# A change to a kernel

A Trainium2 kernel in Tile for eight cores. Each change is traced through the code before it is run; then its result is given, and at the end why.

## The inputs

From the reference program:

~~~python
kernel_name = 'mk_flamingo_gated_d1_seqx_r4_ec1fc5'
~~~

The reference program's inputs, by name, type and shape, before any split over the cores:

~~~text
x: bfloat16 [32, 256, 256]
ctx_1024: bfloat16 [32, 77, 256]
g_xattn: bfloat16 [1]
g_ffn: bfloat16 [1]
L0_xattn_ln_g: bfloat16 [256]
L0_xattn_ln_b: bfloat16 [256]
L0_xattn_w_in: bfloat16 [1024, 256]
L0_xattn_wp_w1: bfloat16 [128, 256]
L0_xattn_wp_b1: bfloat16 [128]
L0_xattn_wp_ln_g: bfloat16 [128]
L0_xattn_wp_ln_b: bfloat16 [128]
L0_xattn_wp_w2: bfloat16 [3, 128]
L0_xattn_wp_b2: bfloat16 [3]
L0_xattn_w_out: bfloat16 [256, 1024]
L0_xattn_b_out: bfloat16 [256]
L0_ffn_Wq: bfloat16 [256, 256]
L0_ffn_Wk: bfloat16 [256, 256]
L0_ffn_Wv: bfloat16 [256, 256]
L0_ffn_Wo: bfloat16 [256, 256]
L0_ffn_Wff: bfloat16 [256, 256]
~~~

## The kernel

This version passes the check below.

~~~python
import contextlib
import numpy as np
import concourse.bass as bass
from concourse import mybir
from concourse.libnrt import (
    PhysicalAddress,
    get_dma_mask_from_physical,
    logical_to_physical_core_id,
)
BF = mybir.dt.bfloat16
F32 = mybir.dt.float32
I32 = mybir.dt.int32
ALU = mybir.AluOpType
ACT = mybir.ActivationFunctionType
AX = mybir.AxisListType
NB = 4
M = 77
H = 8
NTOK = 8192.0
NCTX = 32.0 * 77.0
CH = ("core_a", "core_b", "hbm")
def input_shard_spec():
    return {
        "x": (CH, None, None),
        "ctx_1024": (CH, None, None),
    }
def _const_table():
    t = np.zeros((128, 400), np.float32)
    eye = np.eye(128, dtype=np.float32)
    t[:, 0:128] = eye
    t[:, 128:256] = eye - 1.0 / 128.0
    t[:, 256:384] = 1.0 - eye
    p = np.arange(128)
    odd = (p // 16) % 2
    t[:, 388] = 1.0
    t[:, 390] = (1 - odd) / 16.0
    t[:, 391] = odd / 16.0
    t[:, 392] = p % 32 == 16
    t[:, 393] = p % 32 == 0
    t[:, 394] = 1 - odd
    t[:, 395] = odd
    t[77, 387] = 1.0
    t[:, 388] = 1.0
    return t
def _send_to_rank0(tc, cc, dst_of_rank, src, sem, acquire):
    for arm in tc.SwitchCoreId([mybir.EngineType.Pool], n=256):
        rank = arm.logical % 8
        if rank == 0:
            cc.wait_inc(sem, acquire[1], acquire=[acquire[0]])
            continue
        root = logical_to_physical_core_id(
            arm.logical - rank, arm.node_id_4 & 1, trn_type="TRN2"
        )
        pa = PhysicalAddress.from_phys(root, node_id=arm.node_id_4)
        mask = get_dma_mask_from_physical(arm.pa.phys, root)
        engines = [e for e in range(16) if mask >> e & 1][:8]
        cc.remote_dma(
            dst_of_rank(rank),
            src,
            remote_sem=sem,
            pid=pa.pnc,
            routing_id=arm.pa.rid,
            dma_engine_mask=sum(1 << e for e in engines),
        )
def kernel(tc, ins, outs):
    nc = tc.nc
    V, S, G, T = nc.vector, nc.scalar, nc.gpsimd, nc.tensor
    out = outs[0]
    x, ctx = ins["x"], ins["ctx_1024"]
    table = nc.inline_tensor(_const_table(), name="ctab")
    with contextlib.ExitStack() as es:
        cp = es.enter_context(tc.sbuf_pool(name="const", bufs=1))
        wk = es.enter_context(tc.sbuf_pool(name="work", bufs=2))
        psA = es.enter_context(tc.psum_pool(name="psA", bufs=2))
        psB = es.enter_context(tc.psum_pool(name="psB", bufs=4))
        dr = es.enter_context(tc.tile_pool(name="dr", bufs=1, space=bass.MemoryType.DRAM))
        def big():
            return psA.tile([128, 1024], F32, name="big")
        def mm():
            return psB.tile([128, 512], F32, name="mm")
        def st():
            return mm()
        def q4(name, shape, dt=BF):
            return wk.tile(shape, dt, name=name, tag="q4", bufs=14)
        gat = cp.tile([128, NB, 8, 512], BF, name="gat")
        g8 = cp.tile([128, 8, 2, 260], BF, name="g8")
        cc = es.enter_context(
            tc.collective(
                replica_groups=[list(range(8))],
                shared_outs=[gat[:], g8[:]],
                sems=1 + NB,
            )
        )
        pid = nc.sync.partition_id()
        xs = cp.tile([128, NB, 2, 256], BF, name="xs")
        ctab = cp.tile([128, 400], F32, name="ctabs")
        gb = cp.tile([128, 2, 256], BF, name="gb")
        cx = cp.tile([M, NB, 256], BF, name="cx")
        nc.sync.dma_start(out=xs[:, 0:2], in_=x[0:2].rearrange("b (p j) d -> p b j d", j=2))
        nc.scalar.dma_start(out=xs[:, 2:4], in_=x[2:4].rearrange("b (p j) d -> p b j d", j=2))
        nc.sync.dma_start(out=cx[:], in_=ctx.rearrange("b m d -> m b d"))
        nc.scalar.dma_start(out=gb[:, 0, :], in_=ins["L0_xattn_ln_g"][:].partition_broadcast(128))
        nc.scalar.dma_start(out=gb[:, 1, :], in_=ins["L0_xattn_ln_b"][:].partition_broadcast(128))
        nc.sync.dma_start(out=ctab[:], in_=table[:, :])
        win = q4("win", [128, H, 256])
        nc.sync.dma_start(out=win[:], in_=ins["L0_xattn_w_in"].rearrange("(h d) k -> d h k", h=H))
        wout = q4("wout", [128, 2, 1024])
        nc.sync.dma_start(out=wout[:], in_=ins["L0_xattn_w_out"].rearrange("(o p) k -> p o k", o=2))
        gg = cp.tile([128, 2], BF, name="gg")
        G.dma_start(out=gg[:, 0:1], in_=ins["g_xattn"][:].partition_broadcast(128))
        G.dma_start(out=gg[:, 1:2], in_=ins["g_ffn"][:].partition_broadcast(128))
        w1 = cp.tile([128, 256], BF, name="w1")
        nc.sync.dma_start(out=w1[:], in_=ins["L0_xattn_wp_w1"][:, :])
        wqkv = cp.tile([128, 3, 2, 256], BF, name="wqkv")
        for i, n in enumerate(("Wq", "Wk", "Wv")):
            nc.sync.dma_start(out=wqkv[:, i], in_=ins["L0_ffn_" + n].rearrange("(k p) c -> p k c", k=2))
        wof = cp.tile([128, 2, 512], BF, name="wof")
        nc.sync.dma_start(out=wof[:, :, 0:256], in_=ins["L0_ffn_Wo"].rearrange("(k p) c -> p k c", k=2))
        wff = cp.tile([128, 2, 256], BF, name="wff")
        nc.sync.dma_start(out=wff[:], in_=ins["L0_ffn_Wff"].rearrange("(k p) c -> p k c", k=2))
        wpr = cp.tile([8, 3, 128], BF, name="wpr")
        for i, n in enumerate(("wp_b1", "wp_ln_g", "wp_ln_b")):
            nc.sync.dma_start(out=wpr[:, i], in_=ins["L0_xattn_" + n][:].partition_broadcast(8))
        w2 = cp.tile([8, 3, 128], BF, name="w2")
        nc.sync.dma_start(out=w2[:], in_=ins["L0_xattn_wp_w2"][:, :].partition_broadcast(8))
        b2 = cp.tile([8, 3], BF, name="b2")
        nc.sync.dma_start(out=b2[:], in_=ins["L0_xattn_wp_b2"][:].partition_broadcast(8))
        bo = cp.tile([128, 256], BF, name="bo")
        nc.sync.dma_start(out=bo[:], in_=ins["L0_xattn_b_out"][:].partition_broadcast(128))
        cpow = cp.tile([128, 2, 32], F32, name="cpow")
        V.memset(cpow[:, 0], -0.5)
        V.memset(cpow[:, 1], 0.5)
        ones_b = cp.tile([128, 1], BF, name="ones_b")
        V.memset(ones_b[:], 1.0)
        mean_b = cp.tile([128, 1], BF, name="mean_b")
        V.memset(mean_b[:], 1.0 / 128.0)
        ones8 = cp.tile([8, 128], F32, name="ones8")
        V.memset(ones8[:], 1.0)
        y = cp.tile([128, NB * 2, 258], BF, name="y")
        G.memset(y[:, :, 256:258], 1.0)
        pay = cp.tile([128, 2, 260], BF, name="pay")
        G.memset(pay[:], 0.0)
        tg = cp.tile([128, 2], F32, name="tg")
        def rsqrt(o, i, col=0):
            p, n = o.shape[0], o.shape[1]
            G.tensor_tensor(o, i, cpow[0:p, col, 0:n], op=ALU.pow)
        def ln_stats(xin, ntile, rows, double, tagn):
            mv = wk.tile([128, 4, 2], F32, name="mv", tag=tagn + "mv")
            bs = wk.tile([128, 4, 6], F32, name="bs", tag=tagn + "bs")
            for t in range(ntile):
                V.bn_stats(bs[0:rows, t], xin[:, t, :])
            for t in range(ntile):
                V.bn_aggr(mv[0:rows, t], bs[0:rows, t])
            rs = wk.tile([128, 4], F32, name="rs", tag=tagn + "rs")
            vv = wk.tile([128, 4], F32, name="vv", tag=tagn + "vv")
            if double:
                V.tensor_scalar(vv[0:rows, 0:ntile], mv[0:rows, 0:ntile, 1], 1.0 + 1e-5, 1e-10, op0=ALU.mult, op1=ALU.add)
            else:
                V.tensor_scalar(vv[0:rows, 0:ntile], mv[0:rows, 0:ntile, 1], 1e-5, None, op0=ALU.add)
            rsqrt(rs[0:rows, 0:ntile], vv[0:rows, 0:ntile])
            return mv, rs
        def ln_apply(o, xin, ntile, rows, mv, rs):
            for t in range(ntile):
                V.tensor_scalar(o[:, t, :], xin[:, t, :], mv[0:rows, t, 0:1], rs[0:rows, t : t + 1], op0=ALU.subtract, op1=ALU.mult)
        def ln_apply_act(o, xin, ntile, rows, mv, rs, tagn):
            nb = wk.tile([128, 4], F32, name="nb", tag=tagn + "nb")
            V.scalar_tensor_tensor(nb[0:rows, 0:ntile], mv[0:rows, 0:ntile, 0], -1.0, rs[0:rows, 0:ntile], op0=ALU.mult, op1=ALU.mult)
            for t in range(ntile):
                S.activation(o[:, t, :], xin[:, t, :], ACT.Identity, scale=rs[0:rows, t : t + 1], bias=nb[0:rows, t : t + 1])
        fill = cp.tile([128, 512], BF, name="fill")
        V.memset(fill[:], 0.0)
        def warm(p, n):
            for _ in range(n):
                T.matmul(p[:, 0:512], fill[:, 0:128], fill[:], start=True, stop=True)
        def keep(n, pool=mm):
            warm(pool(), n)
        cb = cp.tile([128, 384], BF, name="cb")
        G.tensor_copy(cb[:], ctab[:, 0:384])
        ident = cb[:, 0:128]
        tmat = cb[:, 0:256]
        offd = cb[:, 256:384]
        e77, ones_f = (ctab[:, c : c + 1] for c in (387, 388))
        qmask, qone, kmask = ([ctab[:, c + e : c + e + 1] for e in range(2)] for c in (390, 392, 394))
        S.activation(tg[:], gg[:], ACT.Tanh)
        xst = []
        for g in range(2):
            xg = xs[:, 2 * g : 2 * g + 2].rearrange("p b j d -> p (b j) d")
            xst.append((xg, ln_stats(xg, 4, 128, True, "l1")))
        wT = cp.tile([128, 2, H, 128], BF, name="wT")
        wcT = cp.tile([128, 2, H, 128], BF, name="wcT")
        wbar = cp.tile([128, 2, H], BF, name="wbar")
        def w_in_part(k, q):
            for c in range(2):
                h0 = 4 * q + 2 * c
                p = mm()
                for i in range(2):
                    T.matmul(p[:, i * 256 : i * 256 + 256], win[:, h0 + i, k * 128 : k * 128 + 128], tmat, start=True, stop=True)
                pv = p[:].rearrange("p (i c) -> p i c", i=2)
                S.copy(wT[:, k, h0 : h0 + 2], pv[:, :, 0:128])
                S.copy(wcT[:, k, h0 : h0 + 2], pv[:, :, 128:256])
        yh = [q4("yh", [128, 4, 256]) for g in range(2)]
        yc = cp.tile([M, NB, 256], BF, name="yc")
        ych = q4("ych", [M, NB, 256])
        cps = big()
        warm(cps, 16)
        def y_scale(g):
            yb = y[:, 4 * g : 4 * g + 4, 0:256]
            V.tensor_tensor(yh[g][:], yh[g][:], gb[:, 0:1, :].to_broadcast([128, 4, 256]), op=ALU.mult)
            V.tensor_tensor(yb, yh[g][:], gb[:, 1:2, :].to_broadcast([128, 4, 256]), op=ALU.add)
        def cov(g):
            for t in range(4 * g, 4 * g + 4):
                for mh in range(2):
                    T.matmul(cps[:, mh * 512 : mh * 512 + 257], y[:, t, mh * 128 : mh * 128 + 128], y[:, t, 0:257], start=(t == 0), stop=(t == 7))
        with tc.high_priority():
            ln_apply(yh[0], xst[0][0], 4, 128, *xst[0][1])
            ln_apply_act(yh[1], xst[1][0], 4, 128, *xst[1][1], "l1")
            y_scale(0)
            cov(0)
            y_scale(1)
            cov(1)
            cst = ln_stats(cx, NB, M, False, "lc")
            ln_apply_act(ych, cx, NB, M, *cst, "lc")
            V.tensor_tensor(ych[:], ych[:], gb[0:M, 0:1, :].to_broadcast([M, NB, 256]), op=ALU.mult)
            V.tensor_tensor(yc[:], ych[:], gb[0:M, 1:2, :].to_broadcast([M, NB, 256]), op=ALU.add)
            ps = st()
            for k in range(2):
                for b in range(NB):
                    T.matmul(ps[:, k : k + 1], yc[:, b, k * 128 : k * 128 + 128], ones_b[0:M], start=(b == 0), stop=(b == NB - 1))
            S.copy(pay[:, :, 0:257], cps[:].rearrange("p (a b) -> p a b", a=2)[:, :, 0:257])
            S.copy(pay[:, :, 257], ps[:, 0:2])
            inc = cc.remote_dma_broadcast_einops(
                g8[:].rearrange("p r a b -> p r (a b)"), pay[:].rearrange("p a b -> p (a b)"), remote_sem=cc.sems[0], repeat="R p f -> S p R f"
            )
            cc.wait_inc(cc.sems[0], inc, acquire=[g8[:]])
        w_in_part(0, 0)
        w_in_part(0, 1)
        w_in_part(1, 0)
        w_in_part(1, 1)
        ps = st()
        for k in range(2):
            for h in range(H):
                T.matmul(ps[:, k * 8 + h : k * 8 + h + 1], win[:, h, k * 128 : k * 128 + 128], mean_b[:], start=True, stop=True)
        S.copy(wbar[:].rearrange("p k h -> p (k h)"), ps[:, 0:16])
        def y_transposed(b):
            yT = wk.tile([128, 2, 256], BF, name="yT", bufs=4)
            p = psB.tile([128, 2, 256], BF, name="trp2", tag="mm")
            for k in range(2):
                for j in range(2):
                    T.transpose(p[:, k, j * 128 : j * 128 + 128], y[:, 2 * b + j, k * 128 : k * 128 + 128], ident)
            V.tensor_copy(yT[:], p[:])
            return yT
        yTs = [y_transposed(0), y_transposed(1)]
        ycT = cp.tile([128, 2, NB, M], BF, name="ycT")
        ycp = psB.tile([128, 2, NB, 128], BF, name="ycp", tag="mm")
        for b in range(NB):
            for k in range(2):
                T.transpose(ycp[:, k, b, 0:M], yc[:, b, k * 128 : k * 128 + 128], ident[0:M, 0:M])
        V.tensor_copy(ycT[:], ycp[:, :, :, 0:M])
        def stats_in(ps, rows, n, tagn):
            sq = wk.tile([128, 2, 32], F32, name="hsq", tag=tagn + "a")
            V.tensor_copy(sq[0:rows, :, 0:n], ps[0:rows, 0 : 2 * n].rearrange("p (a n) -> p a n", a=2))
            return sq
        def head_stats(sq, rows, n, rinv, ratio, tagn):
            nt = wk.tile([128, 3, 32], F32, name="nwt", tag=tagn + "c")
            y0, a, c = (nt[0:rows, k, 0:n] for k in range(3))
            i = sq[0:rows, 0, 0:n]
            t = wk.tile([128, 2, 32], F32, name="hst", tag=tagn + "b")
            t0, t1 = t[0:rows, 0, 0:n], t[0:rows, 1, 0:n]
            V.tensor_scalar(a.bitcast(I32), i.bitcast(I32), 1, None, op0=ALU.logical_shift_right)
            V.tensor_tensor(t0, sq[0:rows, 1, 0:n], sq[0:rows, 1, 0:n], op=ALU.mult)
            V.tensor_scalar(y0.bitcast(I32), a.bitcast(I32), -1, 0x5F3759DF, op0=ALU.mult, op1=ALU.add)
            V.scalar_tensor_tensor(t0, t0, -128.0, i, op0=ALU.mult, op1=ALU.add)
            V.scalar_tensor_tensor(a, y0, -0.5, y0, op0=ALU.mult, op1=ALU.mult)
            V.tensor_scalar(t0, t0, 1.0 / 127.0, 0.0, op0=ALU.mult, op1=ALU.max)
            V.tensor_tensor(c, a, i, op=ALU.mult)
            V.tensor_scalar(t1, t0, 1.0, None, op0=ALU.add)
            V.scalar_tensor_tensor(y0, c, 1.5, y0, op0=ALU.add, op1=ALU.mult)
            V.reciprocal(t1, t1)
            V.scalar_tensor_tensor(a, y0, -0.5, y0, op0=ALU.mult, op1=ALU.mult)
            V.tensor_scalar(t0, t0, 1.0, 2.0, op0=ALU.min, op1=ALU.mult)
            V.tensor_tensor(c, a, i, op=ALU.mult)
            V.tensor_tensor(ratio, t0, t1, op=ALU.mult)
            V.scalar_tensor_tensor(rinv, c, 1.5, y0, op0=ALU.add, op1=ALU.mult)
        fq, sqqs, mix, rqd = {}, {}, {}, {}
        def query(b, q, sq_on_act):
            if q == 0:
                fq[b] = q4("fq", [128, H, 256])
                sqqs[b] = q4("sqq", [128, H, 256])
            for c in range(2):
                h0 = q * 4 + c * 2
                f, s = fq[b][:, h0 : h0 + 2, :], sqqs[b][:, h0 : h0 + 2, :]
                p = mm()
                for i in range(2):
                    for k in range(2):
                        T.matmul(p[:, i * 256 : i * 256 + 256], wT[:, k, h0 + i], yTs[b][:, k], start=(k == 0), stop=(k == 1))
                S.copy(f.rearrange("p h n -> p (h n)"), p[:])
                V.tensor_tensor(s, f, f, op=ALU.mult)
        def query_norms(ps, b):
            c0 = (b % 2) * 16
            for j in range(2):
                for h in range(H):
                    c = c0 + h * 2 + j
                    T.matmul(ps[:, c : c + 1], sqqs[b][:, h, j * 128 : j * 128 + 128], ones_b[:], start=True, stop=True)
                for k in range(2):
                    T.matmul(ps[:, 32 + c0 : 48 + c0].rearrange("p (h j) -> p j h", j=2)[:, j], yTs[b][:, k, j * 128 : j * 128 + 128], wbar[:, k], start=(k == 0), stop=(k == 1))
        def query_stats(ps, g):
            rr = wk.tile([128, 64], BF, name="rr")
            sq = stats_in(ps, 128, 32, "hq")
            head_stats(sq, 128, 32, rr[:, 0:32], rr[:, 32:64], "hq")
            return rr
        def query_rows(rr, g):
            pt = psB.tile([64, 128], BF, name="rrp", tag="mm")
            T.transpose(pt[:], rr[:], ident)
            rT = wk.tile([64, 128], BF, name="rT")
            V.tensor_copy(rT[:], pt[:])
            d = dr.tile([64, 128], BF, name=f"rqd{g}")
            nc.sync.dma_start(out=d[:, :], in_=rT[:])
            for i in range(2):
                b = 2 * g + i
                rqd[b] = q4("rqb", [M, H, 256])
                nc.sync.dma_start(out=rqd[b][:], in_=d[16 * i : 16 * i + 16, :].flatten().rearrange("(h n) -> h n", h=H).partition_broadcast(M))
                mix[b] = q4("mix", [78, H, 256])
                nc.sync.dma_start(out=mix[b][77:78], in_=d[32 + 16 * i : 48 + 16 * i, :].flatten().rearrange("(o h n) -> o h n", o=1, h=H))
        fkT = cp.tile([128, H, NB, 78], BF, name="fkT")
        sqks = []
        def keys(hp):
            p = big()
            for i in range(2):
                for k in range(2):
                    T.matmul(p[:, i * 512 : i * 512 + NB * M], wT[:, k, 2 * hp + i], ycT[:, k].rearrange("p b m -> p (b m)"), start=(k == 0), stop=(k == 1))
            S.copy(
                fkT[:, 2 * hp : 2 * hp + 2, :, 0:M],
                p[:].rearrange("p (i c) -> p i c", i=2)[:, :, 0 : NB * M].rearrange("p i (b m) -> p i b m", b=NB),
            )
            if hp % 2 == 1:
                s = q4("sqk", [128, H // 2, NB, M])
                sl = fkT[:, 2 * hp - 2 : 2 * hp + 2, :, 0:M]
                V.tensor_tensor(s[:], sl, sl, op=ALU.mult)
                sqks.append(s)
        rkA = cp.tile([78, 32], F32, name="rkA")
        G.memset(rkA[:], 0.0)
        kr = cp.tile([M, 32], BF, name="kr")
        def key_norms():
            ps = st()
            for b in range(NB):
                for h in range(H):
                    T.matmul(ps[0:M, b * 8 + h : b * 8 + h + 1], sqks[h // 4][:, h % 4, b], ones_b[:], start=True, stop=True)
            for b in range(NB):
                for k in range(2):
                    T.matmul(ps[0:M, 32 + b * 8 : 40 + b * 8], ycT[:, k, b], wbar[:, k], start=(k == 0), stop=(k == 1))
            head_stats(stats_in(ps, M, 32, "hk"), M, 32, rkA[0:M, :], kr[:], "hk")
        def key_sums():
            ps = st()
            for k in range(2):
                for b in range(NB):
                    T.matmul(ps[:, k * 32 + b * 8 : k * 32 + b * 8 + 8], yc[:, b, k * 128 : k * 128 + 128], kr[:, b * 8 : b * 8 + 8], start=True, stop=True)
            us = cp.tile([128, 2, NB, H], BF, name="us")
            S.copy(us[:].rearrange("p k b h -> p (k b h)"), ps[:, 0:64])
            return us
        def key_rows(us):
            ps = st()
            for h in range(H):
                for k in range(2):
                    T.matmul(ps[:, h * 4 : h * 4 + 4], wT[:, k, h], us[:, k, :, h], start=(k == 0), stop=(k == 1))
            S.copy(fkT[:, :, :, 77], ps[:, 0:32].rearrange("p (h b) -> p h b", h=H))
        woT = cp.tile([128, H, 256], BF, name="woT")
        w1T = cp.tile([128, 2, 128], BF, name="w1T")
        def w_out_part(o, q):
            p = psB.tile([128, 4, 128], BF, name="trp", tag="mm")
            for i in range(4):
                h = q * 4 + i
                T.transpose(p[:, i], wout[:, o, h * 128 : h * 128 + 128], ident)
            S.copy(woT[:, q * 4 : q * 4 + 4, o * 128 : o * 128 + 128], p[:])
        def w1_part():
            p = psB.tile([128, 4, 128], BF, name="trp", tag="mm")
            for k in range(2):
                T.transpose(p[:, k], w1[:, k * 128 : k * 128 + 128], ident)
            S.copy(w1T[:], p[:, 0:2])
        def wff_part():
            wo_T = cp.tile([128, 2, 256], BF, name="wo_T")
            p = psB.tile([128, 4, 128], BF, name="trp", tag="mm")
            for r in range(2):
                for c in range(2):
                    T.transpose(p[:, c * 2 + r], wof[:, r, c * 128 : c * 128 + 128], ident)
            S.copy(wo_T[:], p[:].rearrange("p (c r) f -> p c (r f)", c=2))
            p = mm()
            for r in range(2):
                for c in range(2):
                    T.matmul(p[:, r * 256 : r * 256 + 256], wo_T[:, c, r * 128 : r * 128 + 128], wff[:, c], start=(c == 0), stop=(c == 1))
            S.copy(wof[:, :, 256:512], p[:].rearrange("p (r f) -> p r f", r=2))
        cs = cp.tile([128, 2, 260], BF, name="cs")
        qkg = cp.tile([128, 2, H], BF, name="qkg")
        h1 = cp.tile([8, 128], F32, name="h1")
        hbs = cp.tile([8, 6], F32, name="hbs")
        hmv = cp.tile([8, 4], F32, name="hmv")
        l3 = cp.tile([8, 3, 128], F32, name="l3")
        lg = cp.tile([8, 4], F32, name="lg")
        we = cp.tile([8, 8], F32, name="we")
        aw = cp.tile([8, 2], F32, name="aw")
        dA = cp.tile([8, 2, 8], F32, name="dA")
        ab = cp.tile([78, 2, 8], F32, name="ab")
        sc = cp.tile([78, NB, 8], F32, name="sc")
        pq = cp.tile([128, H], F32, name="pq")
        ss = cp.tile([8, 2], F32, name="ss")
        dec = cp.tile([8, 1], F32, name="dec")
        def covariance_sum():
            csum = big()
            for a in range(2):
                for r in range(8):
                    T.matmul(csum[:, a * 512 : a * 512 + 260], ident, g8[:, r, a], start=(r == 0), stop=(r == 7))
            S.copy(cs[:], csum[:].rearrange("p (a b) -> p a b", a=2)[:, :, 0:260])
        def global_means():
            ps = st()
            for h in range(H):
                for k in range(2):
                    T.matmul(ps[:, 2 * h : 2 + 2 * h], wT[:, k, h], cs[:, k, 256:258], start=(k == 0), stop=(k == 1))
            V.tensor_scalar(qkg[:, 0], ps[:, 0:16].rearrange("p (h c) -> p c h", c=2)[:, 0], 1.0 / NTOK, None, op0=ALU.mult)
            V.tensor_scalar(qkg[:, 1], ps[:, 0:16].rearrange("p (h c) -> p c h", c=2)[:, 1], 1.0 / NCTX, None, op0=ALU.mult)
            ps = st()
            for k in range(2):
                T.matmul(ps[0:8, 0:128], qkg[:, k], w1T[:, k], start=(k == 0), stop=(k == 1))
            V.tensor_tensor(h1[:], ps[0:8, 0:128], wpr[:, 0], op=ALU.add)
        cw = q4("cw", [128, 2, 1024])
        fm = q4("fm", [128, 2, H, 128])
        def corr_left(mh):
            p = big()
            for c in range(2):
                for k in range(2):
                    T.matmul(p[:, c * 512 : c * 512 + 512], cs[:, k, mh * 128 : mh * 128 + 128], wcT[:, k, c * 4 : c * 4 + 4].rearrange("p h d -> p (h d)"), start=(k == 0), stop=(k == 1))
            S.copy(cw[:, mh], p[:])
        def corr_right():
            p = big()
            for h in range(H):
                for k in range(2):
                    T.matmul(p[:, h * 128 : h * 128 + 128], wcT[:, k, h], cw[:, k, h * 128 : h * 128 + 128], start=(k == 0), stop=(k == 1))
            V.scalar_tensor_tensor(fm[:, 0], p[:].rearrange("p (h d) -> p h d", h=H), 1.0 / NTOK, offd.unsqueeze(1).to_broadcast([128, H, 128]), op0=ALU.mult, op1=ALU.mult)
            V.tensor_tensor(fm[:, 1], fm[:, 0], fm[:, 0], op=ALU.mult)
        def corr_norm():
            ps = st()
            for h in range(H):
                T.matmul(ps[:, h : h + 1], fm[:, 1, h], ones_b[:], start=True, stop=True)
            V.tensor_copy(pq[:], ps[:, 0:8])
            ps = st()
            T.matmul(ps[0:8, 0:1], pq[:], ones_f, start=True, stop=True)
            V.tensor_copy(ss[:, 0:1], ps[0:8, 0:1])
            rsqrt(ss[:, 1:2], ss[:, 0:1], 1)
            S.activation(dec[:], ss[:, 1:2], ACT.Exp, scale=-5.0 / 16384.0)
        def mlp_steps():
            yield V.bn_stats(hbs[:], h1[:])
            yield V.bn_aggr(hmv[:, 0:2], hbs[:])
            yield V.tensor_scalar(hmv[:, 2:3], hmv[:, 1:2], 1e-5, None, op0=ALU.add)
            rsqrt(hmv[:, 3:4], hmv[:, 2:3])
            yield
            yield V.tensor_scalar(h1[:], h1[:], hmv[:, 0:1], hmv[:, 3:4], op0=ALU.subtract, op1=ALU.mult)
            yield V.tensor_tensor(h1[:], h1[:], wpr[:, 1], op=ALU.mult)
            yield V.tensor_tensor(h1[:], h1[:], wpr[:, 2], op=ALU.add)
            yield V.scalar_tensor_tensor(l3[:], h1[:].unsqueeze(1).to_broadcast([8, 3, 128]), 0.0, w2[:], op0=ALU.max, op1=ALU.mult)
            yield V.tensor_reduce(lg[:, 0:3], l3[:], axis=AX.X, op=ALU.add)
            yield V.tensor_tensor(lg[:, 0:3], lg[:, 0:3], b2[:], op=ALU.add)
            yield V.tensor_reduce(lg[:, 3:4], lg[:, 0:3], axis=AX.X, op=ALU.max, negate=True)
            S.activation(we[:, 0:3], lg[:, 0:3], ACT.Exp, bias=lg[:, 3:4], accum_out=we[:, 3:4])
            yield
            yield V.reciprocal(we[:, 4:5], we[:, 3:4])
            yield V.tensor_tensor(we[:, 4:5], we[:, 4:5], tg[0:8, 0:1], op=ALU.mult)
        def head_scales():
            V.scalar_tensor_tensor(aw[:, 0:1], we[:, 1:2], dec[:], we[:, 0:1], op0=ALU.mult, op1=ALU.add)
            V.tensor_copy(aw[:, 1:2], we[:, 2:3])
            V.tensor_scalar(aw[:], aw[:], we[:, 4:5], None, op0=ALU.mult)
            for c in range(2):
                V.tensor_scalar(dA[:, c], ctab[0:8, 0:8], aw[:, c : c + 1], None, op0=ALU.mult)
            ps = st()
            T.matmul(ps[:, 0:16], ones8[:], dA[:].rearrange("p a b -> p (a b)"), start=True, stop=True)
            V.tensor_copy(ab[:].rearrange("p a b -> p (a b)"), ps[0:78, 0:16])
            V.tensor_tensor(sc[:], rkA[:].rearrange("p (b h) -> p b h", b=NB), ab[:, 0:1, :].to_broadcast([78, NB, 8]), op=ALU.mult)
            V.scalar_tensor_tensor(sc[:], ab[:, 1:2, :].to_broadcast([78, NB, 8]), e77[0:78], sc[:], op0=ALU.mult, op1=ALU.add)
        def similarity(b, q):
            for c in range(2):
                p = mm()
                h0 = q * 4 + c * 2
                for i in range(2):
                    T.matmul(p[0:M, i * 256 : i * 256 + 256], fkT[:, h0 + i, b, 0:M], fq[b][:, h0 + i], start=True, stop=True)
                V.tensor_tensor(mix[b][0:M, h0 : h0 + 2], p[0:M, :].rearrange("p (h n) -> p h n", h=2), rqd[b][:, h0 : h0 + 2], op=ALU.mult)
        vz = [cp.tile([128, 2, 16, 32], BF, name=f"vz{i}") for i in range(2)]
        G.tensor_scalar(bo[:], bo[:], tg[:, 0:1], None, op0=ALU.mult)
        for b in range(NB):
            G.tensor_tensor(xs[:, b], xs[:, b], bo[:].unsqueeze(1).to_broadcast([128, 2, 256]), op=ALU.add)
        for i in range(2):
            G.memset(vz[i][:], 0.0)
        w1_part()
        with tc.high_priority(400):
            covariance_sum()
            corr_left(0)
            corr_left(1)
            global_means()
            corr_right()
            corr_norm()
            for _ in mlp_steps():
                pass
        query(0, 0, False)
        query(0, 1, False)
        for hp in range(4):
            keys(hp)
        query(1, 0, True)
        query(1, 1, False)
        qn0 = mm()
        query_norms(qn0, 0)
        query_norms(qn0, 1)
        rr0 = query_stats(qn0, 0)
        query_rows(rr0, 0)
        key_norms()
        yTs.append(y_transposed(2))
        yTs.append(y_transposed(3))
        query(2, 0, True)
        query(2, 1, True)
        us = key_sums()
        with tc.high_priority(200):
            head_scales()
        query(3, 0, True)
        query(3, 1, True)
        key_rows(us)
        qn1 = mm()
        query_norms(qn1, 2)
        query_norms(qn1, 3)
        rr1 = query_stats(qn1, 1)
        query_rows(rr1, 1)
        w_out_part(0, 0)
        w_out_part(1, 0)
        w_out_part(0, 1)
        w_out_part(1, 1)
        similarity(0, 0)
        similarity(0, 1)
        similarity(1, 0)
        x1s, xls, xlTs, qTs, kTs, vvs, vws = {}, {}, {}, {}, {}, {}, {}
        def attend_values(b, q):
            if q == 0:
                vws[b] = q4("vw", [78, H, 256])
            for c in range(2):
                p = mm()
                h0 = q * 4 + c * 2
                for i in range(2):
                    T.matmul(p[0:78, i * 256 : i * 256 + 256], fkT[:, h0 + i, b], woT[:, h0 + i], start=True, stop=True)
                for i in range(2):
                    S.activation(vws[b][:, h0 + i], p[0:78, i * 256 : i * 256 + 256], ACT.Copy, scale=sc[:, b, h0 + i : h0 + i + 1])
        pos, x1st = {}, {}
        def attend_out(b, j):
            vw = vws[b]
            if j == 0:
                pos[b] = mm()
            for h in range(H):
                T.matmul(pos[b][:, j * 256 : j * 256 + 256], mix[b][:, h, j * 128 : j * 128 + 128], vw[:, h], start=(h == 0), stop=(h == H - 1))
        def residual(b):
            x1 = cp.tile([128, 2, 256], BF, name=f"x1_{b}")
            V.tensor_tensor(x1[:], pos[b][:].rearrange("p (j d) -> p j d", j=2), xs[:, b], op=ALU.add)
            x1s[b] = x1
            xls[b] = ln_stats(x1, 2, 128, False, "l2")
        def attend_norm(b):
            xl = wk.tile([128, 2, 256], BF, name="xl")
            ln_apply(xl, x1s[b], 2, 128, *xls[b])
            xlTs[b] = xl
        def attend_transposed(b):
            xl = xlTs[b]
            xlT = wk.tile([128, 2, 256], BF, name="xlT")
            p = psB.tile([128, 2, 256], BF, name="trp2", tag="mm")
            for k in range(2):
                for j in range(2):
                    T.transpose(p[:, k, j * 128 : j * 128 + 128], xl[:, j, k * 128 : k * 128 + 128], ident)
            S.copy(xlT[:], p[:])
            xlTs[b] = xlT
        prj = {}
        def project_mm(b, i):
            xlT = xlTs[b]
            p = prj[b, i] = mm()
            for m in range(2):
                for k in range(2):
                    if i < 2:
                        T.matmul(p[:, m * 256 : m * 256 + 256], wqkv[:, i, k, m * 128 : m * 128 + 128], xlT[:, k], start=(k == 0), stop=(k == 1))
                    else:
                        T.matmul(p[:, m * 256 : m * 256 + 256], xlT[:, k, m * 128 : m * 128 + 128], wqkv[:, 2, k], start=(k == 0), stop=(k == 1))
        def project_out(b, i):
            p = prj[b, i]
            if i == 2:
                vvs[b] = cp.tile([128, 2, 256], BF, name=f"vv{b}")
                S.copy(vvs[b][:].rearrange("p j n -> p (j n)"), p[:])
                return
            dst = (qTs, kTs)[i][b] = cp.tile([128, 2, 2, 256], BF, name=f"{'qk'[i]}T{b}")
            for e in range(2):
                o = dst[:, e].rearrange("p m n -> p (m n)")
                if i == 0:
                    V.tensor_scalar(o, p[:], qmask[e], qone[e], op0=ALU.mult, op1=ALU.add)
                else:
                    V.tensor_scalar(o, p[:], kmask[e], None, op0=ALU.mult)
        Es, t1s, pzs, wzs, r1s = {}, {}, {}, {}, {}
        scs = {}
        def scores(b, m, e):
            for g in range(2):
                p = scs[b, m, e, g] = big()
                for kt in range(2):
                    for ii in range(2):
                        i = 2 * g + ii
                        T.matmul(
                            p[:, ii * 512 + kt * 256 : ii * 512 + kt * 256 + 256],
                            kTs[b][32 * i : 32 * i + 32, e, m, kt * 128 : kt * 128 + 128],
                            qTs[b][32 * i : 32 * i + 32, e, m, :],
                            start=True,
                            stop=True,
                        )
        def exps(b, m, e):
            et = Es[b, m, e] = q4("E", [128, 4, 2, 256])
            for g in range(2):
                S.activation(et[:, 2 * g : 2 * g + 2].rearrange("p i k n -> p (i k n)"), scs[b, m, e, g][:], ACT.Exp)
        def fold(b, m, e):
            if e == 0:
                t1s[b, m] = wk.tile([128, 2, 8, 128], BF, name="t1")
            ev = Es[b, m, e][:].rearrange("p i k n -> p (i k) n")
            V.tensor_tensor(t1s[b, m][:, e], ev[:, :, 0:128], ev[:, :, 128:256], op=ALU.add)
        prs = {}
        def row_sums(b, m):
            t1 = t1s[b, m][:].rearrange("p e g n -> p (e g) n")
            pr = prs[b, m] = mm()
            for c in range(4):
                T.matmul(pr[:], ident, t1[:, :, c * 32 : c * 32 + 32], start=(c == 0), stop=(c == 3))
        def values(b, m):
            vzb = vz[b % 2]
            rs = wk.tile([128, 16], F32, name="rsm")
            V.tensor_reduce(rs[:], prs[b, m][:].rearrange("p (g c) -> p g c", c=32), axis=AX.X, op=ALU.add)
            rm = wk.tile([128, 2, 4, 2], F32, name="rin")
            V.reciprocal(rm[:].rearrange("p m i k -> p (m i k)"), rs[:])
            for e in range(2):
                V.tensor_tensor(
                    vzb[:, :, m * 8 : m * 8 + 8].rearrange("p k (i e) (f c) -> p k e i f c", e=2, f=2)[:, :, e, :, e, :],
                    vvs[b][:].rearrange("p k (m i e c) -> p m e k i c", m=2, i=4, e=2)[:, m, e],
                    rm[:, e].rearrange("p i k -> p k i").unsqueeze(3).to_broadcast([128, 2, 4, 16]),
                    op=ALU.mult,
                )
        def attn_out(b, m):
            vzb = vz[b % 2]
            if m == 0:
                pzs[b] = mm()
            for e in range(2):
                for kt in range(2):
                    for i in range(4):
                        T.matmul(
                            pzs[b][32 * i : 32 * i + 32, m * 256 : m * 256 + 256],
                            vzb[:, kt, m * 8 + 2 * i + e],
                            Es[b, m, e][:, i, kt],
                            start=(e == 0 and kt == 0),
                            stop=(e == 1 and kt == 1),
                        )
        zTs, pws = {}, {}
        def ffn_in(b):
            zTs[b] = wk.tile([128, 2, 256], BF, name="zT")
            V.tensor_copy(zTs[b][:].rearrange("p m n -> p (m n)"), pzs[b][:])
        def ffn_mm(b, j):
            p = pws[b, j] = mm()
            for m in range(2):
                T.matmul(p[:], zTs[b][:, m, j * 128 : j * 128 + 128], wof[:, m], start=(m == 0), stop=(m == 1))
        def ffn_norms(b, j):
            if j == 0:
                r1 = wk.tile([128, 4, 2], F32, name="r1", bufs=4)
                nsq = wk.tile([128, 2, 2], F32, name="nsq")
                r1s[b] = (r1, nsq)
                wzs[b] = wk.tile([128, 2, 256], BF, name="wz", bufs=4)
            for c in range(2):
                scr = wk.tile([128, 256], BF, name="scr")
                S.activation(scr[:], pws[b, j][:, c * 256 : c * 256 + 256], ACT.Square, accum_out=r1s[b][1][:, c, j : j + 1])
        def ffn_keep(b, j):
            V.tensor_copy(wzs[b][:, j], pws[b, j][:, 256:512])
        def ffn_scale0(b):
            r1, nsq = r1s[b]
            V.tensor_scalar(r1[:, 0], nsq[:, 0], 1e-24, None, op0=ALU.max)
            rsqrt(r1[:, 1], r1[:, 0])
        def ffn_scale(b):
            r1, nsq = r1s[b]
            V.tensor_tensor(r1[:, 2], nsq[:, 1], r1[:, 1], op=ALU.mult)
            V.tensor_tensor(r1[:, 2], r1[:, 2], r1[:, 1], op=ALU.mult)
            V.tensor_scalar(r1[:, 2], r1[:, 2], 1e-24, None, op0=ALU.max)
            rsqrt(r1[:, 3], r1[:, 2])
        def ffn_gelu(b):
            r1, _ = r1s[b]
            V.tensor_tensor(r1[:, 0], r1[:, 1], r1[:, 3], op=ALU.mult)
            x2 = x1s[b]
            for j in range(2):
                ge = wk.tile([128, 256], BF, name="ge")
                S.activation(ge[:], wzs[b][:, j], ACT.Gelu, scale=r1[:, 0, j : j + 1])
                V.scalar_tensor_tensor(x2[:, j], ge[:], tg[:, 1:2], x1s[b][:, j], op0=ALU.mult, op1=ALU.add)
        def deliver(b):
            x2 = x1s[b]
            _send_to_rank0(
                tc, cc, lambda r, b=b: gat[:, b, r], x2[:].rearrange("p j d -> p (j d)"), cc.sems[1 + b], (gat[:, b], 7 * 8)
            )
            with tc.If(pid == 0):
                nc.sync.dma_start(out=out[b].rearrange("(p j) d -> p (j d)", j=2), in_=x2[:].rearrange("p j d -> p (j d)"))
                nc.sync.dma_start(
                    out=out.rearrange("(r c) (p j) d -> c p r (j d)", c=NB, j=2)[b][:, 1:8], in_=gat[:, b, 1:8]
                )
        slots = {}
        def at(t, f, *args):
            slots.setdefault(t, []).append((f, args))
        s0 = [9, 13, 17, 21]
        p0 = [0, 2, 6, 10]
        idx = [(m, e) for m in range(2) for e in range(2)]
        for b in range(NB):
            for i, (m, e) in enumerate(idx):
                at(s0[b] + 1 + i, exps, b, m, e)
        for b in range(NB):
            t = s0[b]
            for m in range(2):
                at(t + 5 + 2 * m, values, b, m)
                at(t + 6 + 2 * m, attn_out, b, m)
                at(t + 4 + 2 * m, row_sums, b, m)
            for i, (m, e) in enumerate(idx):
                at(t + 2 + i, fold, b, m, e)
        at(0, similarity, 1, 1)
        for b in (2, 3):
            at(p0[b] - 3, similarity, b, 0)
            at(p0[b] - 2, similarity, b, 1)
        for b in range(NB):
            t = p0[b]
            at(t + 3, attend_out, b, 1)
            at(t + 2, attend_out, b, 0)
            at(t + 6, attend_transposed, b)
            for i in range(3):
                at(t + 7, project_mm, b, i)
            at(t, attend_values, b, 0)
            at(t + 1, attend_values, b, 1)
            at(t + 4, residual, b)
            at(t + 5, attend_norm, b)
            for i in range(3):
                at(t + 8, project_out, b, i)
        at(4, wff_part)
        for b in range(NB):
            t = s0[b]
            at(t + 9, ffn_in, b)
            for j in range(2):
                at(t + 10, ffn_mm, b, j)
                at(t + 11, ffn_norms, b, j)
            at(t + 11, ffn_keep, b, 0)
            at(t + 11, ffn_keep, b, 1)
            at(t + 11, ffn_scale0, b)
            at(t + 12, ffn_scale, b)
        for b in range(NB):
            for i, (m, e) in enumerate(idx):
                at(s0[b] + i, scores, b, m, e)
        for b in range(3):
            at(30, ffn_gelu, b)
            at(30, deliver, b)
        at(34, ffn_gelu, 3)
        at(34, deliver, 3)
        for t in sorted(slots):
            for f, args in slots[t]:
                f(*args)
~~~

## The check

Each version is built for the chip and then run in the instruction-level simulator with its race detector on. The run must end, and the outputs must be finite and agree with the reference within bounds. A version can fail by a data race, a semaphore race, a deadlock, NaN or inf, wrong values, a read of memory that it has not written, or a refusal by the build. The simulator fills memory that was never written with NaN and refuses most reads of bytes that still belong to an earlier tile. Tile gives a tile its slot at its first write; tiles of one tag take their slots in the order in which the code first writes them, while other ready work may be reordered; a deadlock over slots is found when the kernel is built.

## Change 1, to the kernel above

~~~diff
--- before.py
+++ after.py
@@ -614,6 +614,47 @@
             ev = Es[b, m, e][:].rearrange("p i k n -> p (i k) n")
             V.tensor_tensor(t1s[b, m][:, e], ev[:, :, 0:128], ev[:, :, 128:256], op=ALU.add)
         prs = {}
+        rsums = cp.tile([128, NB, 2, 16], F32, name="rsums")
+        good = cp.tile([128, NB], F32, name="good")
+        flags = cp.tile([1, NB], I32, name="flags")
+        def check(b0, b1):
+            n = (b1 - b0) * 32
+            rs = rsums[:, b0:b1].rearrange("p b m g -> p (b m g)")
+            ok = wk.tile([128, 3 * 32], F32, name="ok")
+            V.tensor_scalar(ok[:, 0:n], rs, 1e-30, None, op0=ALU.is_gt)
+            V.scalar_tensor_tensor(ok[:, 0:n], rs, 1e30, ok[:, 0:n], op0=ALU.is_lt, op1=ALU.mult, accum_out=good[:, b0 : b0 + 1])
+            p = mm()
+            T.matmul(p[0:1, 0:1], good[:, b0 : b0 + 1], ones_f, start=True, stop=True)
+            V.tensor_scalar(flags[:, b0 : b0 + 1], p[0:1, 0:1], 128.0 * n - 0.5, None, op0=ALU.is_lt)
+        def guarded(b0, b1):
+            engines = tuple(getattr(mybir.EngineType, e) for e in ("PE", "Activation", "DVE", "Pool"))
+            flag = nc.values_load(
+                flags[0:1, b0 : b0 + 1], engines, min_val=0, max_val=1, skip_runtime_bounds_check_because="a comparison result, only tested against zero"
+            )
+            ef = [q4("E", [128, 4, 2, 256]) for _ in range(2)]
+            zt = wk.tile([128, 2, 256], BF, name="zT")
+            with tc.If(flag != 0, preferred_fallthrough_block=False):
+                for b in range(b0, b1):
+                    for m in range(2):
+                        for e in range(2):
+                            scores(b, m, e)
+                            et = Es[b, m, e] = ef[e]
+                            for g in range(2):
+                                p = scs[b, m, e, g][:].rearrange("p (c n) -> p c n", n=256)
+                                nm = wk.tile([128, 4], F32, name="nm", bufs=1)
+                                V.tensor_reduce(nm[:], p, axis=AX.X, op=ALU.max, negate=True)
+                                for c in range(4):
+                                    k = e * 8 + g * 4 + c
+                                    S.activation(et[:, 2 * g + c // 2, c % 2], p[:, c], ACT.Exp, bias=nm[:, c : c + 1], accum_out=rsums[:, b, m, k : k + 1])
+                        values(b, m)
+                        attn_out(b, m)
+                    ffn_in(b, zt)
+                    for j in range(2):
+                        ffn_mm(b, j)
+                        ffn_norms(b, j)
+                        ffn_keep(b, j)
+                    ffn_scale0(b)
+                    ffn_scale(b)
         def row_sums(b, m):
             t1 = t1s[b, m][:].rearrange("p e g n -> p (e g) n")
             pr = prs[b, m] = mm()
@@ -621,10 +662,11 @@
                 T.matmul(pr[:], ident, t1[:, :, c * 32 : c * 32 + 32], start=(c == 0), stop=(c == 3))
         def values(b, m):
             vzb = vz[b % 2]
-            rs = wk.tile([128, 16], F32, name="rsm")
-            V.tensor_reduce(rs[:], prs[b, m][:].rearrange("p (g c) -> p g c", c=32), axis=AX.X, op=ALU.add)
+            rs = rsums[:, b, m]
+            if (b, m) in prs:
+                V.tensor_reduce(rs, prs.pop((b, m))[:].rearrange("p (g c) -> p g c", c=32), axis=AX.X, op=ALU.add)
             rm = wk.tile([128, 2, 4, 2], F32, name="rin")
-            V.reciprocal(rm[:].rearrange("p m i k -> p (m i k)"), rs[:])
+            V.reciprocal(rm[:].rearrange("p m i k -> p (m i k)"), rs)
             for e in range(2):
                 V.tensor_tensor(
                     vzb[:, :, m * 8 : m * 8 + 8].rearrange("p k (i e) (f c) -> p k e i f c", e=2, f=2)[:, :, e, :, e, :],
@@ -647,17 +689,17 @@
                             stop=(e == 1 and kt == 1),
                         )
         zTs, pws = {}, {}
-        def ffn_in(b):
-            zTs[b] = wk.tile([128, 2, 256], BF, name="zT")
+        def ffn_in(b, zt=None):
+            zTs[b] = zt or wk.tile([128, 2, 256], BF, name="zT")
             V.tensor_copy(zTs[b][:].rearrange("p m n -> p (m n)"), pzs[b][:])
         def ffn_mm(b, j):
             p = pws[b, j] = mm()
             for m in range(2):
                 T.matmul(p[:], zTs[b][:, m, j * 128 : j * 128 + 128], wof[:, m], start=(m == 0), stop=(m == 1))
         def ffn_norms(b, j):
-            if j == 0:
+            if b not in r1s:
                 r1 = wk.tile([128, 4, 2], F32, name="r1", bufs=4)
-                nsq = wk.tile([128, 2, 2], F32, name="nsq")
+                nsq = wk.tile([128, 2, 2], F32, name="nsq", bufs=4)
                 r1s[b] = (r1, nsq)
                 wzs[b] = wk.tile([128, 2, 256], BF, name="wz", bufs=4)
             for c in range(2):
@@ -741,6 +783,10 @@
         for b in range(NB):
             for i, (m, e) in enumerate(idx):
                 at(s0[b] + i, scores, b, m, e)
+        at(s0[2] + 8, check, 0, 3)
+        at(s0[3] + 8, check, 3, 4)
+        at(30, guarded, 0, 3)
+        at(34, guarded, 3, 4)
         for b in range(3):
             at(30, ffn_gelu, b)
             at(30, deliver, b)
~~~

### Trace

1. The diff, hunk by hunk.
 - New const tiles: `rsums` [128,4,2,16] F32, `good` [128,4] F32, `flags` [1,4] I32.
 - `check(b0, b1)`: new work tile `ok`, one `mm` bank, writes `good[:, b0]` and `flags[:, b0]`.
 - `guarded(b0, b1)`: `values_load` on four engines, two `q4` tiles `ef`, one `zT` tile, a `tc.If` that recomputes the attention and FFN of b0..b1-1 with max subtraction; new tag `nm`, bufs 1.
 - `values`: the sums go to `rsums[:, b, m]` instead of tile `rsm`; `prs.pop`.
 - `ffn_in(b, zt=None)`; `ffn_norms` makes its tiles only if `b not in r1s`; `nsq` goes from 2 to 4 bufs.
 - Schedule: check at 25 and 29, guarded at 30 and 34.

2. SBUF space, in bytes per partition, each tile rounded to 32. Const pool: 32768 (`gat`) + 8320 + 4096 + 1600 + 1024 + 2048 and the rest down to `qT`/`kT` 16384 gives 121248. Work pool: `q4` 14 × 4096 = 57344; `yT` 4096; `t1` 8192; `xl`, `xlT`, `zT` 2048 each; `wz` 4096; `scr`, `ge` 1024 each; head statistics 3584; `rr`, `rT` 768; LN statistics 1280; `r1` 128, `nsq` 64, `rsm` 128, `rin` 128. Together 209248. The change adds 512 + 32 + 32 + 768 (`ok`, 2 × 384) + 32 + 64 and drops 128: +1312, so 210560. The Trainium skill's SBUF page gives about 208 KiB usable. It fits by about 2,300. PSUM stays at 2 × 4 KiB + 4 × 2 KiB = 16 KiB, already the whole partition, with no new tag.

3. Are `rsums` written before `check` reads them? `s0 = [9, 13, 17, 21]`; `values(2, 1)` is at 17+7 = 24 and `check(0, 3)` at 25. `values(3, 1)` is at 28 and `check(3, 4)` at 29. All 96 and 32 columns are written by `V.tensor_reduce(rs, ...)`. `ok[:, 0:n]` is written by the first instruction and read by the second over the same columns.

4. Operands of `check`. `rs` and `ok` are both SBUF tiles starting at partition 0, so there is no quadrant mismatch. The matmul has `good` [128,1] as stationary and `ones_f` [128,1] as moving, both F32, output `p[0:1, 0:1]`, with K 128 and start=True, the form of `pq` in `corr_norm`. The last compare reads PSUM and writes I32 into SBUF: no narrow PSUM write.

5. Threshold. For n = 96 a good run gives 128·96 = 12288, exact in fp32, and 12288 < 12287.5 is 0. One bad sum gives 12287, flag 1. A NaN fails `is_gt`, giving 0. Suppose `accum_out` combined with op1 rather than adding: `good` would be 1, total 128, flag 1, and the fallback would run. Both paths then have to be right, so the fallback is traced too.

6. Fallback indices. `scores` writes two `big` tiles, [128, 2×512], each (ii, kt, n). `p` is viewed as c = 2·ii + kt, 4 × 256. The exp goes to `et[:, 2 * g + c // 2, c % 2]`: for g=1, c=3 this is i=3, kt=1. The sum goes to k = e·8 + 4 + 3 = 15 for e=1, the (e, i, k) order that `rm` [128,2,4,2] uses and that `t1` "(e g)" gave. The max is taken over the 256 queries of a row, and the sum over the same row divides `vvs`, so the factor exp(-max) cancels. All 16 columns are rewritten per (b, m) before `values`.

7. Would `values` in the fallback reduce a dead bank? `prs.pop((b, m))` removed the key at the first call, so `(b, m) in prs` is false and only `rsums` is read. `vz[b % 2]` is rewritten in the same diagonal blocks; the zero blocks from `G.memset` stay. b=3's use of `vz[1]` is coded at 26 to 29, before 30, and is tracked as a dependence.

8. Is anything the fallback reads already released? `kTs`, `qTs`, `vvs`, `x1s` have one `cp` name per b. `wof` is const. `wzs` and `r1` had 4 bufs; `nsq` had 2, and by slot 30 `nsq` of b=3 does not come until 32, but the fallback accesses b=0's and b=1's too, so b=2's would have found both slots held. `nsq` with `bufs=4` closes that. `if b not in r1s` keeps the same tiles on the second call, where the old `j == 0` test would have made new ones.

9. Does a skipped branch leave something unwritten? After it, `ffn_gelu` reads `r1[:, 1]`, `r1[:, 3]` and `wzs`, written unconditionally: b=2 has `ffn_scale` at 29, b=3 at 33. For a single slot number, the ordering is by registration: `ffn_in(3)` at 30 precedes `guarded(0, 3)`, which precedes the gelus; at 34 `guarded(3, 4)` comes first. `ef` and `zt` are read only inside the If.

10. Slot deadlock. Inside the If, `big`: two tiles per `scores`, both consumed before the next pair; 2 slots suffice, and the last outside ones, `scs[3, 1, 1]`, are read at 25. `mm`: `pzs[b]`, then `pws` for j=0 and 1 in turn, at most 3 with lagging releases; outside, `pzs[3]` is read by `ffn_in(3)`, coded before the If, and `pws[3]` come after it. `nm` with one slot: reduce, four activations, next reduce; every reader precedes the next writer in the code. `zT` has 2 slots: the first If's `zt` needs `zTs[2]` done (`ffn_mm` at 27). The `ef` pair needs 2 of 14 `q4` slots; the E tiles of b=2 were read by 25 and `mix`, `vw` earlier. No later work is needed by any holder. `check` at 25 takes a bank beside `pzs[2]` and `prs[3, 0]`: 3 of 4.

11. `ef[e]` is one tile rewritten for each (b, m). `attn_out` of the previous (b, m) reads it before the next exps, a write-after-read hazard that Tile tracks by tile access history.

12. The engines in the branch: PE (scores, attention, FFN), ACT (exps, Square), DVE, and Pool through `rsqrt`. These are exactly the four given to `values_load`; no DMA is inside. Pool touches only `r1` and `cpow` in SBUF, not PSUM. The load of `flags` follows its DVE write by tracked dependence. Whether the builder accepts `preferred_fallthrough_block` and the register load on PE is not decided by printed lines; nothing shown opposes it.

13. Weighing. No fault was found. The riskiest new accesses are the conditional rewrites of `r1s`, `wzs` and `nsq` late in the run, closed by `bufs=4` and `if b not in r1s`; next is the SBUF sum, closed with about 2,300 bytes spare. The forecast is that the version passes, with the remaining doubt on how the builder treats tiles first written in the branch.

Verdict before the run: it passes the check (chance of passing: 76 in 100).

### Result

The version passed the check.

## Why change 1 passed

A near version deadlocked:

~~~text
concourse.bass_interp.DeadlockException: Deadlock detected!
Tile zT_2034 (needed by I-1900, BassTileConditionalBlock from kernel.py::634) is waiting for a slot of tag 'zT' (without tag= or offset=, a tile's tag is its name) of pool 'work' (bufs=2); only 1 of that tag's slots is held (by zT_1892), but this control-flow block can't start until as many are free as its body uses.
If the tiles on a line above must be live at the same time, raise bufs= for their tag or give some of them another tag.
Core 0, ins I-2372, InstTensorTensor from kernel.py::720 deadlocked waiting for instruction I-2053, InstTensorTensor from kernel.py::146 to complete in instruction I-2372
[cut]
~~~

From that version to this one:

~~~diff
--- before.py
+++ after.py
@@ -632,4 +632,6 @@
                 flags[0:1, b0 : b0 + 1], engines, min_val=0, max_val=1, skip_runtime_bounds_check_because="a comparison result, only tested against zero"
             )
+            ef = [q4("E", [128, 4, 2, 256]) for _ in range(2)]
+            zt = wk.tile([128, 2, 256], BF, name="zT")
             with tc.If(flag != 0, preferred_fallthrough_block=False):
                 for b in range(b0, b1):
@@ -637,8 +639,8 @@
                         for e in range(2):
                             scores(b, m, e)
-                            et = Es[b, m, e] = q4("E", [128, 4, 2, 256])
+                            et = Es[b, m, e] = ef[e]
                             for g in range(2):
                                 p = scs[b, m, e, g][:].rearrange("p (c n) -> p c n", n=256)
-                                nm = wk.tile([128, 4], F32, name="nm")
+                                nm = wk.tile([128, 4], F32, name="nm", bufs=1)
                                 V.tensor_reduce(nm[:], p, axis=AX.X, op=ALU.max, negate=True)
                                 for c in range(4):
@@ -647,5 +649,5 @@
                         values(b, m)
                         attn_out(b, m)
-                    ffn_in(b)
+                    ffn_in(b, zt)
                     for j in range(2):
                         ffn_mm(b, j)
@@ -688,6 +690,6 @@
                         )
         zTs, pws = {}, {}
-        def ffn_in(b):
-            zTs[b] = wk.tile([128, 2, 256], BF, name="zT")
+        def ffn_in(b, zt=None):
+            zTs[b] = zt or wk.tile([128, 2, 256], BF, name="zT")
             V.tensor_copy(zTs[b][:].rearrange("p m n -> p (m n)"), pzs[b][:])
         def ffn_mm(b, j):
~~~

The riskiest spot is `tc.If` entering while tile `zT` of b=3 is live. At slot 30 `ffn_in(3)` (21+9) is coded before `guarded(0, 3)`, but its readers, `ffn_mm(3, j)`, come at slot 31, after the block. So one of the two `zT` slots is held across the block.

The deciding rule comes from the message: a control-flow block "can't start until as many are free as its body uses". The near version called `ffn_in(b)` for b = 0, 1, 2 inside the body, each making a `zT`. With bufs=2 the body likely counted as two, while only one was free. The holder `zT_1892` is likely b=3's. Its readers need `mm` slots, and those tiles are first written after the body's own `mm` tiles, so they likely could not run ahead of the block. The block thus waited on work behind it.

Here `zt = wk.tile([128, 2, 256], BF, name="zT")` is made once before the If, and `ffn_in(b, zt)` rewrites it for every b. The body needs one slot, and b=2's was finished at slot 27. Ordinary tracked dependences order the rewrites. At slot 34 b=3's readers have already been coded, so `guarded(3, 4)` finds a slot too.

On a chip. No chip run of this version is shown, and a pass in the simulator leaves that open.

The trace in hindsight. The forecast was right. Step 10 decided it: it gave the If's `zt` the slot left by `zTs[2]` (`ffn_mm` at 27), which is correct. One clause there is false: "No later work is needed by any holder". `zTs[3]`, written at slot 30 before `guarded(0, 3)`, is held until `ffn_mm(3, j)` at slot 31, after the block; that is what deadlocked the near version. Step 10 also never applied the entry rule that the message states, and counted tiles in code order only. The SBUF total in step 2 recounts to 210560 with about 2,300 bytes spare. The pass settles step 12's doubt about the branch argument and the register load being accepted by the build. Whether the fallback's arm was taken is not shown.

To carry over. When a conditional block is added to a Tile schedule, count for each tag the slots (at most `bufs`) that the tiles first written in its body need against those free at its entry; tiles written before the block whose readers are coded after it and cannot run ahead of it still hold theirs. Making one tile outside and rewriting it in the body lowers that count.
